# A change to a kernel

A Trainium2 kernel in Tile for eight cores. Each change is traced through the code before it is run; then its result is given, and at the end why.

## The inputs

From the reference program:

~~~python
kernel_name = 'mk_macaron_d1_jaxref_r8_93d57e'
_drawn_inputs = setup_float32
def setup_float32(seed: int=0):
    np.random.seed(seed)
    _w = jnp.asarray
    def _L0_attn_setup():
        import jax, jax.numpy as jnp
        import numpy as np
        B, L, IN_DIM = (4, 256, 128)
        H, D = (16, 64)
        OUT_DIM = 128
        key = jax.random.key(0)
        k1, k2, k3 = jax.random.split(key, 3)
        inputs = jax.random.normal(k1, (B, L, IN_DIM), dtype=jnp.float32)
        W_qkv = jax.random.normal(k2, (IN_DIM, 3 * H * D), dtype=jnp.float32) * IN_DIM ** (-0.5)
        W_out = jax.random.normal(k3, (H * D, OUT_DIM), dtype=jnp.float32) * (H * D) ** (-0.5)
        return {'inputs': inputs, 'W_qkv': W_qkv, 'W_out': W_out}
    _L0_attn_in = _L0_attn_setup()
    def _L0_ffn_setup():
        import jax, jax.numpy as jnp
        import numpy as np
        E, K = (8, 4)
        B, S, D = (4, 128, 128)
        H = D * 2 * 4 // 3
        def _swiglu(u, w1, w2, w3):
            h = jnp.einsum('...d,hd->...h', u, w1)
            v = jnp.einsum('...d,hd->...h', u, w2)
            return jnp.einsum('...h,dh->...d', jax.nn.sigmoid(h) * h * v, w3)
        key = jax.random.key(0)
        ks = jax.random.split(key, 9)
        std = 0.02
        return {'x': jax.random.normal(ks[0], (B, S, D), jnp.float32), 'Wg': jax.random.normal(ks[1], (E, D), jnp.float32) * std, 'routing_bias': jnp.zeros((E,), jnp.float32), 'W1': jax.random.normal(ks[2], (E, H, D), jnp.float32) * std, 'W2': jax.random.normal(ks[3], (E, H, D), jnp.float32) * std, 'W3': jax.random.normal(ks[4], (E, D, H), jnp.float32) * std, 'Ws1': jax.random.normal(ks[5], (H, D), jnp.float32) * std, 'Ws2': jax.random.normal(ks[6], (H, D), jnp.float32) * std, 'Ws3': jax.random.normal(ks[7], (D, H), jnp.float32) * std}
    _L0_ffn_in = _L0_ffn_setup()
    _d = {'L0_attn_inputs': _L0_attn_in['inputs'], 'L0_attn_W_qkv': _L0_attn_in['W_qkv'], 'L0_attn_W_out': _L0_attn_in['W_out'], 'L0_ffn_Wg': _L0_ffn_in['Wg'], 'L0_ffn_routing_bias': _L0_ffn_in['routing_bias'], 'L0_ffn_W1': _L0_ffn_in['W1'], 'L0_ffn_W2': _L0_ffn_in['W2'], 'L0_ffn_W3': _L0_ffn_in['W3'], 'L0_ffn_Ws1': _L0_ffn_in['Ws1'], 'L0_ffn_Ws2': _L0_ffn_in['Ws2'], 'L0_ffn_Ws3': _L0_ffn_in['Ws3']}
    _x0 = _d['L0_attn_inputs']
    _d['L0_attn_inputs'] = jax.random.normal(jax.random.fold_in(jax.random.key(0), 1), (4, 512, 128), dtype=_x0.dtype)
    del _x0
    return _d
def setup_float32(seed=0):
    import zlib
    import numpy as np
    out = dict(_drawn_inputs(seed))
    spreads = {'L0_ffn_routing_bias': (0.0, 0.8)}
    factors = {'L0_ffn_Wg': 8.0,
     'L0_ffn_W1': 8.0,
     'L0_ffn_W2': 8.0,
     'L0_ffn_W3': 8.0,
     'L0_ffn_Ws1': 6.105,
     'L0_ffn_Ws2': 6.013,
     'L0_ffn_Ws3': 6.045}
    for name, (base, spread) in spreads.items():
        noise = np.random.default_rng([zlib.crc32(name.encode()), seed]).standard_normal(out[name].shape)
        drawn = base * np.exp(spread * noise) if base else spread * noise
        out[name] = jnp.asarray(drawn.astype(out[name].dtype))
    for name, factor in factors.items():
        out[name] = (out[name] * factor).astype(out[name].dtype)
    return out
def setup_inputs():
    return {k: jnp.asarray(v).astype(jnp.bfloat16) for k, v in setup_float32(0).items()}
~~~

## The kernel

This version passes the check below. Parts that the changes do not touch are left out, as marked.

~~~python
import numpy as np
import concourse.bass as bass
import concourse.tile as tile
from concourse import mybir
from concourse.masks import make_identity
from concourse.libnrt import PhysicalAddress, get_dma_mask_from_physical
F32, BF16, I32 = mybir.dt.float32, mybir.dt.bfloat16, mybir.dt.int32
ACT = mybir.ActivationFunctionType
ALU = mybir.AluOpType
AX = mybir.AxisListType
ENG = mybir.EngineType
GROUP = [list(range(8))]
H = 341
C, CS = 115, 113
OWN = (CS, CS, C)
W2O, W3O, WP = C + 1, 2 * C + 2, 2 * C + 2 + 128
def input_shard_spec():
    every = ("core_a", "core_b", "hbm")
    return {
        "L0_attn_inputs": (("core_a", "core_b"), "hbm", None),
        "L0_attn_W_out": ("hbm", None),
        "L0_ffn_W1": (every, None, None),
        "L0_ffn_W2": (every, None, None),
        "L0_ffn_W3": (every, None, None),
    }
def mask_table():
    return np.triu(np.ones((128, 128), np.float32))
def kernel(tc, ins, outs):
    nc = tc.nc
    ins = {k: v[tuple(slice(None) for _ in v.shape)] for k, v in ins.items()}
    out = outs[0][:, :, :]
    with (
        tc.sbuf_pool(name="const", bufs=1) as const,
        tc.psum_pool(name="ps", bufs=1) as ps,
    ):
        k = Kernel()
        k.tc, k.nc, k.ins, k.out, k.const, k.ps = tc, nc, ins, out, const, ps
        k.every = [const.tile([128, 8, WP], BF16, name=f"every{c}") for c in range(3)]
        k.xrecv = [const.tile([128, 128], BF16, name=f"xrecv{t}") for t in range(2)]
        k.yrecv = [const.tile([128, 128], BF16, name=f"yrecv{t}") for t in range(2)]
        k.orecv = [const.tile([128, 8, 128], BF16, name=f"orecv{t}") for t in range(2)]
        with tc.collective(
            replica_groups=GROUP,
            shared_outs=[e[:] for e in k.every + k.xrecv + k.yrecv + k.orecv],
            sems=9,
        ) as cc:
            k.cc = cc
            k.s_w, k.s_x, k.s_y, k.s_o = cc.sems[0:3], cc.sems[3:5], cc.sems[5:7], cc.sems[7:9]
            with tc.manual_schedule(engines={ENG.PE, ENG.Activation, ENG.DVE, ENG.Pool, ENG.SP}):
                k.run()
BIAS = {'weights': -0.9, 'ln a': 8.1, 'shared': 1.8, 'gate a': 7.9, 'xw 0': 4.3, 'ffn a0': 10.9, 'xw 1': -1.9, 'ffn a1': -6.5, 'G': 4.3, 'ln b0': 1.9, 'ln b1': -6.7, 'u 0': 5.3, 'v 0': -6.0, 'u 1': -14.8, 'v 1': 0.2, 'A1 0': -5.4, 'A1 1': -1.9, 'A2 0': 3.4, 'A2 1': 1.7, 'A3 0': 7.9, 'A3 1': 10.9, 'B1 0': 8.4, 'B1 1': 6.6, 'B2 0': 5.4, 'B2 1': 1.0, 'B3 0': 5.9, 'B3 1': -1.0, 'B4 0': 6.9, 'B4 1': 6.9, 'o 0': 4.3, 'o 1': 11.5, 'ln c0': 11.2, 'ln c1': 8.7, 'gate c0': 11.7, 'ffn c0': 3.1, 'gate c1': 0.9, 'ffn c1': -0.5}
class Task:
    __slots__ = ("eng", "dur", "fn", "deps", "succ", "banks", "at", "lat", "rank", "i", "start", "end", "used", "group")
    def __init__(self, i, eng, dur, fn, banks, at, lat):
        self.i, self.eng, self.dur, self.fn, self.banks, self.at, self.lat = i, eng, dur, fn, banks, at, lat
        self.deps, self.succ, self.rank = set(), set(), None
        self.start = self.end = self.used = None
class Plan:
    LAT = {"pe": 0.19, "dve": 0.15, "act": 0.17, "pool": 0.15, "sp": 0.1}
    def __init__(self, banks):
        self.tasks, self.readers, self.writers, self.ready = [], {}, {}, {}
        self.banks, self.users, self.B = banks, {}, {}
        self.group = ""
    def arrives(self, key, at):
        self.ready[key] = at
    def add(self, eng, dur, fn, r=(), w=(), acc=(), bank=(), at=0.0, lat=None):
        t = Task(len(self.tasks), eng, dur, fn, tuple(bank), at, lat)
        t.group = self.group
        for k in r:
            t.at = max(t.at, self.ready.get(k, 0.0))
            t.deps |= set(self.writers.get(k, ()))
            self.readers.setdefault(k, []).append(t)
        for k in acc:
            t.deps |= set(self.readers.get(k, ()))
            self.writers.setdefault(k, []).append(t)
        for k in w:
            t.deps |= set(self.readers.get(k, ())) | set(self.writers.get(k, ()))
            self.writers[k], self.readers[k] = [t], []
        t.deps.discard(t)
        for b in t.banks:
            self.users.setdefault(b, []).append(t)
        self.tasks.append(t)
        return t
    def latency(self, a, b):
        if a.lat is not None:
            return a.lat
        if a.used == "pe" and b.eng == "pe":
            return 0.0
        return self.LAT[a.used]
    def rank(self):
        for t in self.tasks:
            for d in t.deps:
                d.succ.add(t)
        for t in reversed(self.tasks):
            dur = min(t.dur.values()) if isinstance(t.dur, dict) else t.dur
            lat = t.lat if t.lat is not None else 0.17
            t.rank = dur + max((n.rank + lat for n in t.succ), default=0.0)
        for t in self.tasks:
            t.rank += BIAS.get(t.group, 0.0)
    def run(self, free, heat=None):
        self.rank()
        free = dict(free)
# ... lines 103 to 105 left out
        left = {b: len(u) for b, u in self.users.items()}
# ... lines 107 to 109 left out
        while cand:
# ... lines 111 to 156 left out
            for n in t.succ:
                waiting[n] -= 1
                if not waiting[n]:
                    cand.append(n)
        assert all(t.start is not None for t in self.tasks)
# ... lines 162 to 170 left out
def dve_ps(n):
    return (64 + n) / 960
def act_ps(n):
    return 0.051 + n / 1200
def cols(n, k=1):
    return k * (n * 0.000513 + 0.003)
class Kernel:
    def pair_put(self, dst, src, sem):
        for arm in self.tc.SwitchCoreId([ENG.Pool], n=128):
            me = arm.pa.phys
            to = PhysicalAddress.from_phys(me ^ 1)
            mask = get_dma_mask_from_physical(me, me ^ 1)
            self.cc.remote_dma(dst, src, remote_sem=sem, pid=to.pnc, routing_id=to.rid, dma_engine_mask=mask)
    def f32(self, key):
        return self.plan.B[key]
    def b16(self, key):
        return self.plan.B[key][:].bitcast(BF16)
    def layernorm(self, x, xk, t, tag, rstd):
        nc, add = self.nc, self.plan.add
        st = self.sb([128, 6], F32, f"st{tag}")
# ... lines 191 to 207 left out
    def newton(self, mv, rs, tag):
        nc, add = self.nc, self.plan.add
# ... lines 210 to 218 left out
        def steps():
            g.tensor_scalar(out=rs[:].bitcast(I32), in0=z[:], scalar1=-1.0, scalar2=float(0x5F3759DF),
                            op0=ALU.mult, op1=ALU.add)
            for _ in range(2):
                g.tensor_tensor(out=q[:], in0=rs[:], in1=rs[:], op=ALU.mult)
                g.tensor_tensor(out=q[:], in0=q[:], in1=v[:], op=ALU.mult)
                g.tensor_scalar(out=q[:], in0=q[:], scalar1=-0.5, scalar2=1.5, op0=ALU.mult, op1=ALU.add)
                g.tensor_tensor(out=rs[:], in0=rs[:], in1=q[:], op=ALU.mult)
        add("pool", 2.4, steps, r=[f"nz{tag}", f"nv{tag}"], w=[f"rs{tag}"])
    def router(self, xT, xk, tag, scale, wt):
        nc, add = self.nc, self.plan.add
        n = len(xT)
        gate, top, ex, sel, th, den = (
            self.sb([128, n, 8], F32, f"{m}{tag}") for m in ("gate", "top", "ex", "sel", "th", "den"))
        tot = self.sb([128, n], F32, f"tot{tag}")
        gk = f"gp{tag}"
        def gates():
            for t in range(n):
                nc.tensor.matmul(self.f32(gk)[:, t * 8:t * 8 + 8], lhsT=xT[t], rhs=self.wgT[:], start=True, stop=True)
        def tops():
            for t in range(n):
                nc.vector.max(out=top[:, t, :], in_=gate[:, t, :])
        def k(m):
            return m + tag
        add("pe", 0.03 * n, gates, r=xk + ["wgT"], w=[gk], bank=[gk])
        add("dve", 0.085, lambda: nc.vector.tensor_tensor(
            out=gate[:], in0=self.f32(gk)[:, 0:8 * n].rearrange("p (t e) -> p t e", t=n),
            in1=self.biasb[:].unsqueeze(1).to_broadcast([128, n, 8]), op=ALU.add),
            r=[gk, "biasb"], w=[k("gate")], bank=[gk])
        add("dve", 0.077 * n, tops, r=[k("gate")], w=[k("top")])
        add("dve", 0.085, lambda: nc.vector.tensor_tensor(
            out=ex[:], in0=gate[:], in1=top[:, :, 0:1].to_broadcast([128, n, 8]), op=ALU.subtract),
            r=[k("gate"), k("top")], w=[k("ex")])
        add("dve", 0.085, lambda: nc.vector.tensor_tensor(
            out=sel[:], in0=gate[:], in1=top[:, :, 3:4].to_broadcast([128, n, 8]), op=ALU.is_ge),
            r=[k("gate"), k("top")], w=[k("sel")])
        add("act", 0.107, lambda: nc.scalar.activation(out=th[:], in_=ex[:], func=ACT.Tanh, scale=0.5),
            r=[k("ex"), "tab"], w=[k("th")])
        add("dve", 0.077, lambda: nc.vector.tensor_scalar(
            out=den[:], in0=th[:], scalar1=-1.0, scalar2=1.0, op0=ALU.mult, op1=ALU.add), r=[k("th")], w=[k("den")])
        add("dve", 0.13, lambda: nc.vector.reciprocal(out=den[:], in_=den[:]), r=[k("den")], w=[k("dinv")])
        add("dve", 0.085, lambda: nc.vector.scalar_tensor_tensor(
            out=ex[:], in0=th[:], scalar=1.0, in1=den[:], op0=ALU.add, op1=ALU.mult),
            r=[k("th"), k("dinv"), k("ex")], w=[k("e")])
        add("dve", 0.085, lambda: nc.vector.tensor_tensor(out=sel[:], in0=sel[:], in1=ex[:], op=ALU.mult),
            r=[k("sel"), k("e")], w=[k("se")])
        add("dve", 0.085, lambda: nc.vector.tensor_reduce(out=tot[:], in_=sel[:], axis=AX.X, op=ALU.add),
            r=[k("se")], w=[k("tot")])
        add("dve", 0.081, lambda: nc.vector.reciprocal(out=tot[:], in_=tot[:]), r=[k("tot")], w=[k("rtot")])
        add("dve", 0.13, lambda: nc.vector.scalar_tensor_tensor(
            out=wt[:], in0=sel[:], scalar=scale, in1=tot[:].unsqueeze(2).to_broadcast([128, n, 8]),
            op0=ALU.mult, op1=ALU.mult), r=[k("se"), k("rtot")], w=[k("w")])
    def wsl(self, e, c, lo, n, rows=128):
        return self.shared[0:rows, c, lo:lo + n] if e < 0 else self.every[c][0:rows, e, lo:lo + n]
    def wkeys(self, unit):
        return sorted({f"shared{c}" if e < 0 else f"every{c}" for e, c in unit})
    def hidden(self, tag, unit, xT, xk, rhs, rk):
        nc, add = self.nc, self.plan.add
        m = len(unit)
        n = m * 128
        s = self.sb([128, 512], BF16, f"s{tag}")
        g = self.sb([128, 512], BF16, f"g{tag}")
        def mm(key, lo, src):
            def fn():
                for i, (e, c) in enumerate(unit):
                    nc.tensor.matmul(self.f32(key)[0:C, i * 128:(i + 1) * 128], lhsT=self.wsl(e, c, lo, C), rhs=src(e),
                                     start=True, stop=True)
            return fn
        a, b = f"h1{tag}", f"h2{tag}"
        add("pe", cols(128, m), mm(a, 0, lambda e: xT), r=[xk] + self.wkeys(unit), w=[a], bank=[a])
        add("act", act_ps(n), lambda: nc.scalar.activation(
            out=s[0:C, 0:n], in_=self.f32(a)[0:C, 0:n], func=ACT.Silu), r=[a, "tab"], w=[f"s{tag}"], bank=[a])
        add("pe", cols(128, m), mm(b, W2O, rhs), r=rk + [a] + self.wkeys(unit), w=[b], bank=[b])
        add("dve", dve_ps(n), lambda: nc.vector.tensor_tensor(
            out=g[0:C, 0:n], in0=s[0:C, 0:n], in1=self.f32(b)[0:C, 0:n], op=ALU.mult),
            r=[f"s{tag}", b], w=[f"g{tag}"], bank=[b])
        return g
    def w3(self, acc, g, gk, unit, sel, last):
        def fn():
            for i in sel:
                e, c = unit[i]
                first = acc not in self.begun
                self.begun.add(acc)
                self.left[acc] -= 1
                self.nc.tensor.matmul(
                    self.f32(acc)[:, 0:128], lhsT=g[0:C, i * 128:(i + 1) * 128],
                    rhs=self.wsl(e, c, W3O, 128, C), start=first, stop=self.left[acc] == 0, skip_group_check=True)
        self.left[acc] = self.left.get(acc, 0) + len(sel)
        self.plan.add("pe", cols(128, len(sel)), fn, r=[gk] + self.wkeys([unit[i] for i in sel]), acc=[acc], bank=[acc])
    def sb(self, shape, dt, name):
        return self.const.tile(shape, dt, name=name)
    def heat(self, bank, n):
        for _ in range(n):
            self.nc.tensor.matmul(bank[:, 0:256], lhsT=self.warm[:, 0:128], rhs=self.warm[:, 0:256],
                                  start=True, stop=True)
    def run(self):
        nc, cc, ins, sb = self.nc, self.cc, self.ins, self.sb
        banks = [self.ps.tile([128, 512], F32, name=f"bank{i}") for i in range(8)]
        plan = self.plan = Plan(banks)
        add = plan.add
        self.begun, self.left = set(), {}
        nc.scalar.preload_act_table_set("natural_log_exp_and_others")
        raw1, raw3 = {}, {}
        for k in "es":
            for m in "12":
                raw1[k + m] = sb([128, 3, 128], BF16, f"raw{k}{m}")
            raw3[k] = sb([128, H], BF16, f"raw{k}3")
        mine = [sb([128, WP], BF16, f"mine{c}") for c in range(3)]
        self.shared = shared = sb([128, 3, WP], BF16, "shared")
        self.warm = sb([128, 512], BF16, "warm")
        nc.vector.memset(self.warm[:], 0.0)
# ... lines 330 to 334 left out
        def rows(w):
            return bass.AP(tensor=w.tensor, offset=w.offset, ap=[[128, C], [CS * 128, 3], [1, 128]])
        x0 = sb([128, 2, 128], BF16, "x0")
        nc.sync.dma_start(out=raw1["e1"][0:C], in_=rows(ins["L0_ffn_W1"][0]))
        nc.scalar.dma_start(out=raw1["e2"][0:C], in_=rows(ins["L0_ffn_W2"][0]))
        nc.sync.dma_start(out=raw3["e"][:], in_=ins["L0_ffn_W3"][0])
        nc.scalar.dma_start(out=x0[:], in_=ins["L0_attn_inputs"][0].rearrange("(t p) d -> p t d", t=2))
        nc.sync.dma_start(out=raw1["s1"][0:C], in_=rows(ins["L0_ffn_Ws1"]))
        nc.sync.dma_start(out=raw1["s2"][0:C], in_=rows(ins["L0_ffn_Ws2"]))
        nc.sync.dma_start(out=raw3["s"][:], in_=ins["L0_ffn_Ws3"])
        plan.arrives("rawe", 3.3)
        plan.arrives("x0", 3.4)
        plan.arrives("raws", 4.8)
        self.ident = ident = sb([128, 128], BF16, "ident")
        make_identity(nc, ident[:])
        wg = sb([8, 128], BF16, "wg")
        nc.gpsimd.dma_start(out=wg[:], in_=ins["L0_ffn_Wg"])
        self.biasb = sb([128, 8], BF16, "biasb")
        nc.gpsimd.dma_start(
            out=self.biasb[:], in_=ins["L0_ffn_routing_bias"].unsqueeze(0).to_broadcast([128, 8]))
        plan.arrives("wg", 4.8)
        plan.arrives("biasb", 5.0)
        half = nc.gpsimd.snap(nc.gpsimd.partition_id() % 2)
        halfv = nc.vector.snap(nc.vector.partition_id() % 2)
        wqkv = sb([128, 3, 512], BF16, "wqkv")
        wv = ins["L0_attn_W_qkv"].rearrange("d (t two c) -> two d t c", t=3, two=2)
        mask = sb([128, 128], BF16, "mask")
        table = nc.inline_tensor(mask_table().astype(mybir.dt.np(BF16)), name="causal_table")
        wo = sb([128, 4, 128], BF16, "wo")
        vaug = sb([128, 4, 8, 65], BF16, "vaug")
        self.wgT = sb([128, 8], BF16, "wgT")
        def prep(k, c, dst, key, engs):
            n = OWN[c]
            pk = f"pw{k}{c}"
            def turn():
                p = self.b16(pk)
                nc.tensor.transpose(p[:, 0:C], raw1[k + "1"][0:C, c, :], ident[0:C, 0:C])
                nc.tensor.transpose(p[:, W2O:W2O + C], raw1[k + "2"][0:C, c, :], ident[0:C, 0:C])
                nc.tensor.transpose(p[0:n, W3O:WP], raw3[k][:, c * CS:c * CS + n], ident[:])
            def out(e):
                copy = nc.vector.tensor_copy if e == "dve" else nc.scalar.copy
                p = self.b16(pk)
                copy(dst[:, 0:W3O].rearrange("p (m n) -> p m n", m=2)[:, :, 0:C],
                     p[:, 0:W3O].rearrange("p (m n) -> p m n", m=2)[:, :, 0:C])
                copy(dst[0:n, W3O:], p[0:n, W3O:WP])
            add("pe", 0.3, turn, r=[f"raw{k}", "ident"], w=[pk], bank=[pk])
            add(None, {e: {"dve": 0.32, "act": 0.4}[e] for e in engs}, out, r=[pk], w=[key], bank=[pk])
        incs = [0, 0, 0]
        def gather(c):
            def fn():
                incs[c] = cc.remote_dma_broadcast_einops(
                    self.every[c][:], mine[c][:], remote_sem=self.s_w[c], repeat="R p f -> S p R f")
            add("pool", 0.1, fn, r=[f"mine{c}"], w=[f"sent{c}"])
        plan.group = "weights"
# ... lines 389 to 391 left out
        def loads():
            nc.gpsimd.dma_start(out=wqkv[:], in_=wv[bass.ds(half, 1)].rearrange("o d t c -> (o d) t c"))
            nc.gpsimd.dma_start(out=mask[:], in_=table[:, :])
            nc.gpsimd.dma_start(out=wo[:], in_=ins["L0_attn_W_out"].rearrange("(c p) d -> p c d", p=128))
            nc.gpsimd.memset(vaug[:, :, :, 64:65], 1.0)
        add("pool", 2.0, loads, r=["sent0", "sent1", "sent2"], w=["loads"])
        for c in range(3):
            add("pool", 0.1, lambda c=c: cc.wait_inc(self.s_w[c], incs[c], acquire=[self.every[c][:]]),
                r=["loads"], w=[f"every{c}"], at=(6.6, 8.7, 10.8)[c])
        plan.arrives("wqkv", 13.2)
        plan.arrives("mask", 13.4)
        plan.arrives("wo", 14.2)
        plan.group = "ln a"
        xT = [sb([128, 128], BF16, f"xTa{t}") for t in range(2)]
# ... lines 406 to 410 left out
        plan.group = "shared"
# ... lines 412 to 417 left out
        plan.group = "gate a"
# ... lines 419 to 424 left out
        def scale_x(t, q):
            key = f"xb{t}{q}"
            wb = sb([128, 512], BF16, f"wb{t}{q}")
            def mm():
                for i in range(4):
                    nc.tensor.matmul(
                        self.f32(key)[:, i * 128:(i + 1) * 128],
                        lhsT=wt[:, t, q * 4 + i:q * 4 + i + 1].to_broadcast([128, 128]),
                        rhs=ident[:], start=True, stop=True)
# ... lines 434 to 455 left out
        plan.group = "G"
        wT = [sb([128, 4, 128], BF16, f"wT{m}") for m in range(2)]
        G = sb([128, 8, 128], BF16, "G")
        for m in range(2):
            def turn(m=m):
                for c in range(4):
                    nc.tensor.transpose(
                        self.b16(f"wt{m}")[:, c * 128:(c + 1) * 128], wqkv[:, m, c * 128:(c + 1) * 128], ident[:])
# ... lines 464 to 467 left out
        for a in range(2):
            def mm(a=a):
                for c in range(4):
                    nc.tensor.matmul(
                        self.f32(f"gm{a}")[:, c * 128:(c + 1) * 128], lhsT=wT[0][a * 64:(a + 1) * 64, c, :],
                        rhs=wT[1][a * 64:(a + 1) * 64, c, :], start=True, stop=True, skip_group_check=True)
# ... lines 474 to 478 left out
        xa = [sb([128, 2, 128], BF16, f"xa{t}") for t in range(2)]
        xsend = [sb([128, 128], BF16, f"xsend{t}") for t in range(2)]
        def exchange(kind, t, dst, src, sem):
            add("pool", 0.35, lambda: self.pair_put(dst, src, sem), r=[f"{kind}send{t}"], w=[f"{kind}put{t}"], lat=0.4)
            add("pool", 0.1, lambda: cc.wait_inc(sem, 16, acquire=[dst]), r=[f"{kind}put{t}"], w=[f"{kind}recv{t}"])
        for t in range(2):
            plan.group = f"ln b{t}"
# ... lines 486 to 495 left out
        uT = [sb([128, 8, 2, 128], BF16, f"uT{t}") for t in range(2)]
        onorm = [sb([128, 2, 8, 64], BF16, f"onorm{t}") for t in range(2)]
        oT = [sb([128, 4, 2, 128], BF16, f"oT{t}") for t in range(2)]
        x2 = sb([128, 2, 128], F32, "x2")
        both = {"act": act_ps(512), "dve": dve_ps(512)}
        def u_mm(t, p):
            key = f"u{t}{p}"
            def mm():
                for i in range(2):
                    nc.tensor.matmul(self.f32(key)[:, i * 256:(i + 1) * 256], lhsT=G[:, 2 * p + i, :],
                                     rhs=xa[t][:].rearrange("p s n -> p (s n)"), start=True, stop=True)
            add("pe", cols(256, 2), mm, r=[f"xa{t}", "G0", "G1"], w=[key], bank=[key])
            add(None, both, lambda e: self.copy(
                e, uT[t][:, 2 * p:2 * p + 2].rearrange("p h s n -> p (h s n)"), self.f32(key)[:]),
                r=[key], w=[f"uT{t}{p}"], bank=[key])
        def v_mm(s, t):
            key = f"v{s}{t}"
            add("pe", cols(512), lambda: nc.tensor.matmul(
                self.f32(key)[:], lhsT=xa[t][:, s, :], rhs=wqkv[:, 2, :], start=True, stop=True),
                r=[f"xa{t}", "wqkv", "loads"], w=[key], bank=[key])
            add(None, both, lambda e: self.copy(
                e, vaug[:, 2 * s + t, :, 0:64], self.f32(key)[:].rearrange("p (h f) -> p h f", h=8)),
                r=[key, "loads"], w=[f"vaug{s}{t}"], bank=[key])
        UNITS = {
# ... lines 520 to 522 left out
        WIDE = ("A1", "B1", "B2")
        MASKED = ("A1", "A2", "B2", "B4")
        def scores(kind, n):
            s, tk, tq = UNITS[kind]
            key = f"{kind}{n}"
            kv = xa[tk][:, s, :]
            P = sb([128, 512], BF16, f"P{key}")
            heads = [2 * n, 2 * n, 2 * n + 1, 2 * n + 1] if kind in WIDE else [4 * n + j for j in range(4)]
            def mm():
                if kind in WIDE:
                    for i in range(2):
                        nc.tensor.matmul(self.f32(key)[:, i * 256:(i + 1) * 256], lhsT=kv,
                                         rhs=uT[tq][:, 2 * n + i, :, :], start=True, stop=True)
                else:
                    nc.tensor.matmul(self.f32(key)[:], lhsT=kv, rhs=uT[tq][:, 4 * n:4 * n + 4, 1, :],
                                     start=True, stop=True)
            add("pe", cols(512), mm, r=[f"xa{tk}"] + sorted({f"uT{tq}{h // 2}" for h in heads}), w=[key], bank=[key])
            add("act", act_ps(512), lambda: nc.scalar.activation(
                out=P[:], in_=self.f32(key)[:], func=ACT.Exp, scale=0.125), r=[key, "tab"], w=[f"P{key}"], bank=[key])
            if kind in MASKED:
                step = 2 if kind in WIDE else 1
                d = P[:].rearrange("p (j n) -> p j n", n=128)[:, 0:4:step, :]
                m = mask[:].unsqueeze(1).to_broadcast([128, 4 // step, 128])
                add(None, {"dve": 0.2, "pool": 0.63} if step == 2 else {"dve": 0.335},
                    lambda e: (nc.vector if e == "dve" else nc.gpsimd).tensor_tensor(out=d, in0=d, in1=m, op=ALU.mult),
                    r=[f"P{key}", "mask", "loads"], w=[f"P{key}m"])
            pk = f"P{key}m" if kind in MASKED else f"P{key}"
            for half_ in range(2):
                pair = heads[2 * half_] // 2
                js = range(4) if kind in WIDE else range(2 * half_, 2 * half_ + 2)
                if kind in WIDE and half_:
                    break
                okey = f"o{tq}{pair}"
                def pv(js=js, okey=okey):
                    for j in js:
                        h, sq = heads[j], (j % 2 if kind in WIDE else 1)
                        o = self.f32(okey)[:, 0:260].rearrange("p (i s f) -> p i s f", i=2, s=2)
                        first = okey not in self.begun
                        self.begun.add(okey)
                        nc.tensor.matmul(
                            o[:, h % 2, sq, :], lhsT=P[:, j * 128:(j + 1) * 128], rhs=vaug[:, 2 * s + tk, h, :],
                            start=first, stop=True, skip_group_check=True)
                add("pe", 0.066 * len(js), pv, r=[pk, f"vaug{s}{tk}"], acc=[okey], bank=[okey])
        def norm(t, p):
            okey = f"o{t}{p}"
            r = sb([128, 2, 2], F32, f"r{t}{p}")
            def o():
                return self.f32(okey)[:, 0:260].rearrange("p (i s f) -> p i s f", i=2, s=2)
            add("dve", 0.09, lambda: nc.vector.reciprocal(out=r[:], in_=o()[:, :, :, 64]),
                r=[okey], w=[f"r{t}{p}"], bank=[okey])
            add("dve", 0.335, lambda: nc.vector.tensor_tensor(
                out=onorm[t][:, :, 2 * p:2 * p + 2, :].rearrange("p s h f -> p h s f"), in0=o()[:, :, :, 0:64],
                in1=r[:].unsqueeze(3).to_broadcast([128, 2, 2, 64]), op=ALU.mult),
                r=[okey, f"r{t}{p}"], w=[f"on{t}{p}"], bank=[okey])
        def o_turn(t, g):
            key = f"ot{t}{g}"
            def mm():
                for c in range(2):
                    for s in range(2):
                        j = c * 2 + s
                        nc.tensor.transpose(
                            self.b16(key)[:, j * 128:(j + 1) * 128],
                            onorm[t][:, s, 4 * g + 2 * c:4 * g + 2 * c + 2, :].rearrange("p h f -> p (h f)"), ident[:])
            add("pe", cols(128, 4), mm, r=[f"on{t}{2 * g}", f"on{t}{2 * g + 1}"], w=[key], bank=[key])
            add(None, {"act": act_ps(512), "dve": 0.33}, lambda e: self.copy(
                e, oT[t][:, 2 * g:2 * g + 2].rearrange("p c s n -> p (c s n)"), self.b16(key)[:, 0:512]),
                r=[key], w=[f"oT{t}{g}"], bank=[key])
        ysend = [sb([128, 128], BF16, f"ysend{t}") for t in range(2)]
        x1y = [sb([128, 128], F32, f"x1y{t}") for t in range(2)]
        def project(t):
            key = f"y{t}"
            def mm(g):
                for c in (2 * g, 2 * g + 1):
                    for s in range(2):
                        nc.tensor.matmul(
                            self.f32(key)[:, s * 128:(s + 1) * 128], lhsT=oT[t][:, c, s, :], rhs=wo[:, c, :],
                            start=(c == 0 and s == 0), stop=(c == 3), skip_group_check=True)
            add("pe", cols(128, 4), lambda: mm(0), r=[f"oT{t}0", "wo", "loads"], w=[f"ya{t}"], bank=[key])
            add("pe", cols(128, 4), lambda: mm(1), r=[f"oT{t}1", f"ya{t}"], w=[key], bank=[key])
            add("dve", 0.2, lambda: nc.vector.tensor_copy(
                ysend[t][:], self.f32(key)[:, bass.ds(128 - halfv * 128, 128)]),
                r=[key], w=[f"ysend{t}"], bank=[key])
            exchange("y", t, self.yrecv[t][:], ysend[t][:], self.s_y[t])
            add("dve", 0.2, lambda: nc.vector.tensor_tensor(
                out=x1y[t][:], in0=self.f32(key)[:, bass.ds(halfv * 128, 128)], in1=x1[:, t, :], op=ALU.add),
                r=[key, f"x1{t}"], w=[f"x1y{t}"], bank=[key])
            add("dve", 0.2, lambda: nc.vector.tensor_tensor(
                out=x2[:, t, :], in0=x1y[t][:], in1=self.yrecv[t][:], op=ALU.add),
                r=[f"x1y{t}", f"yrecv{t}"], w=[f"x2{t}"])
        for t in range(2):
            plan.group = f"u {t}"
            for p in range(4):
                u_mm(t, p)
            plan.group = f"v {t}"
            for s in range(2):
                v_mm(s, t)
        for kind in UNITS:
            for n in range(4 if kind in WIDE else 2):
                plan.group = f"{kind} {n // 2 if kind in WIDE else n}"
                scores(kind, n)
        for t in range(2):
            plan.group = f"o {t}"
            for p in range(4):
                norm(t, p)
            for g in range(2):
                o_turn(t, g)
            project(t)
        xT2 = [sb([128, 128], BF16, f"xTc{t}") for t in range(2)]
        w2 = [sb([128, 1, 8], F32, f"wtc{t}") for t in range(2)]
        for t in range(2):
            plan.group = f"ln c{t}"
            self.layernorm(x2, f"x2{t}", t, f"c{t}", "act" if t == 0 else "pool")
            add("dve", 0.13, lambda t=t: nc.vector.tensor_copy(xT2[t][:], self.b16(f"ltc{t}")[:, 0:128]),
                r=[f"ltc{t}"], w=[f"xTc{t}"], bank=[f"ltc{t}"])
            if t == 0:
                add("act", 1.283, lambda: nc.scalar.preload_act_table_set("silu_and_others"), w=["tab"])
        chunks = [(e, c) for e in range(-1, 8) for c in range(3)]
        units = [chunks[i:i + 4] for i in range(0, 27, 4)]
        ysum = sb([128, 2, 128], F32, "ysum")
        ypool = sb([128, 2, 128], F32, "ypool")
        xo = [sb([128, 128], BF16, f"xo{t}") for t in range(2)]
        def finish(t, e):
            acc = f"accc{t}{e}"
            w = w2[t][:, 0, e:e + 1]
            wk = f"wc{t}"
            if e < 0:
                add("dve", 0.2, lambda: nc.vector.scalar_tensor_tensor(
                    out=ysum[:, t, :], in0=self.f32(acc)[:, 0:128], scalar=0.5, in1=x2[:, t, :],
                    op0=ALU.mult, op1=ALU.add), r=[acc, f"x2{t}"], w=[f"ysum{t}"], bank=[acc])
            elif e < 5:
                wy = ypool[:, t, :] if e == 0 else sb([128, 128], F32, f"wy{t}{e}")[:]
                yk = f"ypool{t}" if e == 0 else f"wy{t}{e}"
                add("act", 0.25, lambda: nc.scalar.activation(
                    out=wy, in_=self.f32(acc)[:, 0:128], func=ACT.Copy, scale=w), r=[acc, wk], w=[yk], bank=[acc])
                if e:
                    add("pool", 0.35, lambda: nc.gpsimd.tensor_tensor(
                        out=ypool[:, t, :], in0=ypool[:, t, :], in1=wy, op=ALU.add), r=[yk], w=[f"ypool{t}"])
            else:
                if e == 7:
                    add("dve", 0.2, lambda: nc.vector.tensor_tensor(
                        out=ysum[:, t, :], in0=ysum[:, t, :], in1=ypool[:, t, :], op=ALU.add),
                        r=[f"ypool{t}"], w=[f"ysum{t}"])
                add("dve", 0.26, lambda: nc.vector.scalar_tensor_tensor(
                    out=xo[t][:] if e == 7 else ysum[:, t, :], in0=self.f32(acc)[:, 0:128], scalar=w,
                    in1=ysum[:, t, :], op0=ALU.mult, op1=ALU.add),
                    r=[acc, wk], w=[f"ysum{t}"] + ([f"xo{t}"] if e == 7 else []), bank=[acc])
        for t in range(2):
            plan.group = f"gate c{t}"
            self.router([xT2[t][:]], [f"xTc{t}"], f"c{t}", 0.5, w2[t])
            for u, unit in enumerate(units):
                plan.group = f"ffn c{t}"
                tag = f"c{t}{u}"
                g = self.hidden(tag, unit, xT2[t][:], f"xTc{t}", lambda e, t=t: xT2[t][:], [f"xTc{t}"])
                for e in sorted({e for e, _ in unit}):
                    sel = [i for i, (e_, _) in enumerate(unit) if e_ == e]
                    self.w3(f"accc{t}{e}", g, f"g{tag}", unit, sel, False)
            for e in range(-1, 8):
                finish(t, e)
            self.output(t, xo[t])
        plan.run({"pe": 0.4, "dve": 1.0, "act": 1.7, "pool": 3.4, "sp": 5.0}, self.heat)
    def copy(self, e, dst, src):
        (self.nc.scalar.copy if e == "act" else self.nc.vector.tensor_copy)(dst, src)
    def output(self, t, xo):
        nc, cc, add = self.nc, self.cc, self.plan.add
        dst = self.orecv[t]
        incs = []
        add("pool", 0.1, lambda: incs.append(cc.remote_dma_broadcast_einops(
            dst[:], xo[:], remote_sem=self.s_o[t], repeat="R p f -> S p R f")), r=[f"xo{t}"], w=[f"oput{t}"], lat=1.4)
        add("pool", 0.1, lambda: cc.wait_inc(self.s_o[t], incs[0], acquire=[dst[:]]), r=[f"oput{t}"], w=[f"orecv{t}"])
        ov = self.out.rearrange("g (two t p) d -> t p (g two) d", two=2, t=2)[t]
        add("sp", 0.7, lambda: nc.sync.dma_start(out=ov[:, 0:4, :], in_=dst[:, 0:4, :]), r=[f"orecv{t}"], w=[f"od{t}"])
        add("act", 0.1, lambda: nc.scalar.dma_start(out=ov[:, 4:8, :], in_=dst[:, 4:8, :]), r=[f"orecv{t}"], w=[f"oe{t}"])
~~~

## The check

Each version is built for the chip and then run in the instruction-level simulator with its race detector on. The run must end, and the outputs must be finite and agree with the reference within bounds. A version can fail by a data race, a semaphore race, a deadlock, NaN or inf, wrong values, a read of memory that it has not written, or a refusal by the build. The simulator fills memory that was never written with NaN and refuses most reads of bytes that still belong to an earlier tile. Tile gives a tile its slot at its first write; tiles of one tag take their slots in the order in which the code first writes them, while other ready work may be reordered; a deadlock over slots is found when the kernel is built.

## Change 1, to the kernel above

~~~diff
--- before.py
+++ after.py
@@ -25,6 +25,13 @@
     }
 def mask_table():
     return np.triu(np.ones((128, 128), np.float32))
+def far_table():
+    q = np.arange(128)[:, None, None]
+    own = np.arange(4)[None, :, None] * 128
+    t, s, n = np.meshgrid(np.arange(2), np.arange(2), np.arange(128), indexing="ij")
+    kv = ((2 * s + t) * 128 + n).reshape(1, 1, 512)
+    return np.where(kv <= own + q, 0.0, -1e30).astype(np.float32)
+SUMS = (1e-20, 1e20)
 def kernel(tc, ins, outs):
     nc = tc.nc
     ins = {k: v[tuple(slice(None) for _ in v.shape)] for k, v in ins.items()}
@@ -34,18 +41,23 @@
         tc.psum_pool(name="ps", bufs=1) as ps,
     ):
         k = Kernel()
+        k.tiles = {}
         k.tc, k.nc, k.ins, k.out, k.const, k.ps = tc, nc, ins, out, const, ps
         k.every = [const.tile([128, 8, WP], BF16, name=f"every{c}") for c in range(3)]
         k.xrecv = [const.tile([128, 128], BF16, name=f"xrecv{t}") for t in range(2)]
         k.yrecv = [const.tile([128, 128], BF16, name=f"yrecv{t}") for t in range(2)]
         k.orecv = [const.tile([128, 8, 128], BF16, name=f"orecv{t}") for t in range(2)]
+        k.badrecv = const.tile([128, 8, 2], BF16, name="badrecv")
+        k.yall = [const.tile([128, 8, 128], BF16, name=f"yall{t}") for t in range(2)]
+        k.oagain = [const.tile([128, 8, 128], BF16, name=f"oagain{t}") for t in range(2)]
         with tc.collective(
             replica_groups=GROUP,
-            shared_outs=[e[:] for e in k.every + k.xrecv + k.yrecv + k.orecv],
-            sems=9,
+            shared_outs=[e[:] for e in k.every + k.xrecv + k.yrecv + k.orecv + [k.badrecv] + k.yall + k.oagain],
+            sems=14,
         ) as cc:
             k.cc = cc
             k.s_w, k.s_x, k.s_y, k.s_o = cc.sems[0:3], cc.sems[3:5], cc.sems[5:7], cc.sems[7:9]
+            k.s_bad, k.s_yall, k.s_oagain = cc.sems[9], cc.sems[10:12], cc.sems[12:14]
             with tc.manual_schedule(engines={ENG.PE, ENG.Activation, ENG.DVE, ENG.Pool, ENG.SP}):
                 k.run()
 BIAS = {'weights': -0.9, 'ln a': 8.1, 'shared': 1.8, 'gate a': 7.9, 'xw 0': 4.3, 'ffn a0': 10.9, 'xw 1': -1.9, 'ffn a1': -6.5, 'G': 4.3, 'ln b0': 1.9, 'ln b1': -6.7, 'u 0': 5.3, 'v 0': -6.0, 'u 1': -14.8, 'v 1': 0.2, 'A1 0': -5.4, 'A1 1': -1.9, 'A2 0': 3.4, 'A2 1': 1.7, 'A3 0': 7.9, 'A3 1': 10.9, 'B1 0': 8.4, 'B1 1': 6.6, 'B2 0': 5.4, 'B2 1': 1.0, 'B3 0': 5.9, 'B3 1': -1.0, 'B4 0': 6.9, 'B4 1': 6.9, 'o 0': 4.3, 'o 1': 11.5, 'ln c0': 11.2, 'ln c1': 8.7, 'gate c0': 11.7, 'ffn c0': 3.1, 'gate c1': 0.9, 'ffn c1': -0.5}
@@ -285,7 +297,7 @@
                                      start=True, stop=True)
             return fn
         a, b = f"h1{tag}", f"h2{tag}"
-        add("pe", cols(128, m), mm(a, 0, lambda e: xT), r=[xk] + self.wkeys(unit), w=[a], bank=[a])
+        add("pe", cols(128, m), mm(a, 0, lambda e: xT), r=[xk] + rk[1:] + self.wkeys(unit), w=[a], bank=[a])
         add("act", act_ps(n), lambda: nc.scalar.activation(
             out=s[0:C, 0:n], in_=self.f32(a)[0:C, 0:n], func=ACT.Silu), r=[a, "tab"], w=[f"s{tag}"], bank=[a])
         add("pe", cols(128, m), mm(b, W2O, rhs), r=rk + [a] + self.wkeys(unit), w=[b], bank=[b])
@@ -306,7 +318,9 @@
         self.left[acc] = self.left.get(acc, 0) + len(sel)
         self.plan.add("pe", cols(128, len(sel)), fn, r=[gk] + self.wkeys([unit[i] for i in sel]), acc=[acc], bank=[acc])
     def sb(self, shape, dt, name):
-        return self.const.tile(shape, dt, name=name)
+        if name not in self.tiles:
+            self.tiles[name] = self.const.tile(shape, dt, name=name)
+        return self.tiles[name]
     def heat(self, bank, n):
         for _ in range(n):
             self.nc.tensor.matmul(bank[:, 0:256], lhsT=self.warm[:, 0:128], rhs=self.warm[:, 0:256],
@@ -315,8 +329,9 @@
         nc, cc, ins, sb = self.nc, self.cc, self.ins, self.sb
         banks = [self.ps.tile([128, 512], F32, name=f"bank{i}") for i in range(8)]
         plan = self.plan = Plan(banks)
-        add = plan.add
         self.begun, self.left = set(), {}
+        def add(*a, **kw):
+            return self.plan.add(*a, **kw)
         nc.scalar.preload_act_table_set("natural_log_exp_and_others")
         raw1, raw3 = {}, {}
         for k in "es":
@@ -355,7 +370,11 @@
         plan.arrives("wg", 4.8)
         plan.arrives("biasb", 5.0)
         half = nc.gpsimd.snap(nc.gpsimd.partition_id() % 2)
-        halfv = nc.vector.snap(nc.vector.partition_id() % 2)
+        pidv = nc.vector.partition_id()
+        halfv = nc.vector.snap(pidv % 2)
+        other = pidv // 2 * 2 + (1 - halfv)
+        ones = sb([128, 128], BF16, "ones")
+        nc.vector.memset(ones[:], 1.0)
         wqkv = sb([128, 3, 512], BF16, "wqkv")
         wv = ins["L0_attn_W_qkv"].rearrange("d (t two c) -> two d t c", t=3, two=2)
         mask = sb([128, 128], BF16, "mask")
@@ -563,16 +582,17 @@
                             o[:, h % 2, sq, :], lhsT=P[:, j * 128:(j + 1) * 128], rhs=vaug[:, 2 * s + tk, h, :],
                             start=first, stop=True, skip_group_check=True)
                 add("pe", 0.066 * len(js), pv, r=[pk, f"vaug{s}{tk}"], acc=[okey], bank=[okey])
+        rall = sb([128, 2, 4, 4], F32, "rall")
         def norm(t, p):
             okey = f"o{t}{p}"
-            r = sb([128, 2, 2], F32, f"r{t}{p}")
+            r = rall[:, t, p, :].rearrange("p (i s) -> p i s", i=2)
             def o():
                 return self.f32(okey)[:, 0:260].rearrange("p (i s f) -> p i s f", i=2, s=2)
-            add("dve", 0.09, lambda: nc.vector.reciprocal(out=r[:], in_=o()[:, :, :, 64]),
+            add("dve", 0.09, lambda: nc.vector.reciprocal(out=r, in_=o()[:, :, :, 64]),
                 r=[okey], w=[f"r{t}{p}"], bank=[okey])
             add("dve", 0.335, lambda: nc.vector.tensor_tensor(
                 out=onorm[t][:, :, 2 * p:2 * p + 2, :].rearrange("p s h f -> p h s f"), in0=o()[:, :, :, 0:64],
-                in1=r[:].unsqueeze(3).to_broadcast([128, 2, 2, 64]), op=ALU.mult),
+                in1=r.unsqueeze(3).to_broadcast([128, 2, 2, 64]), op=ALU.mult),
                 r=[okey, f"r{t}{p}"], w=[f"on{t}{p}"], bank=[okey])
         def o_turn(t, g):
             key = f"ot{t}{g}"
@@ -589,7 +609,14 @@
                 r=[key], w=[f"oT{t}{g}"], bank=[key])
         ysend = [sb([128, 128], BF16, f"ysend{t}") for t in range(2)]
         x1y = [sb([128, 128], F32, f"x1y{t}") for t in range(2)]
-        def project(t):
+        def exchange_all(t):
+            incs = []
+            add("pool", 0.3, lambda: incs.append(cc.remote_dma_broadcast_einops(
+                self.yall[t][:], ysend[t][:], remote_sem=self.s_yall[t], repeat="R p f -> S p R f")),
+                r=[f"ysend{t}"], w=[f"yput{t}"], lat=1.4)
+            add("pool", 0.1, lambda: cc.wait_inc(self.s_yall[t], incs[0], acquire=[self.yall[t][:]]),
+                r=[f"yput{t}"], w=[f"yrecv{t}"])
+        def project(t, safe):
             key = f"y{t}"
             def mm(g):
                 for c in (2 * g, 2 * g + 1):
@@ -602,12 +629,16 @@
             add("dve", 0.2, lambda: nc.vector.tensor_copy(
                 ysend[t][:], self.f32(key)[:, bass.ds(128 - halfv * 128, 128)]),
                 r=[key], w=[f"ysend{t}"], bank=[key])
-            exchange("y", t, self.yrecv[t][:], ysend[t][:], self.s_y[t])
+            if safe:
+                exchange_all(t)
+            else:
+                exchange("y", t, self.yrecv[t][:], ysend[t][:], self.s_y[t])
+            yr = self.yall[t][:, bass.ds(other, 1), :].rearrange("p o n -> p (o n)") if safe else self.yrecv[t][:]
             add("dve", 0.2, lambda: nc.vector.tensor_tensor(
                 out=x1y[t][:], in0=self.f32(key)[:, bass.ds(halfv * 128, 128)], in1=x1[:, t, :], op=ALU.add),
                 r=[key, f"x1{t}"], w=[f"x1y{t}"], bank=[key])
             add("dve", 0.2, lambda: nc.vector.tensor_tensor(
-                out=x2[:, t, :], in0=x1y[t][:], in1=self.yrecv[t][:], op=ALU.add),
+                out=x2[:, t, :], in0=x1y[t][:], in1=yr, op=ALU.add),
                 r=[f"x1y{t}", f"yrecv{t}"], w=[f"x2{t}"])
         for t in range(2):
             plan.group = f"u {t}"
@@ -624,9 +655,109 @@
             plan.group = f"o {t}"
             for p in range(4):
                 norm(t, p)
+        plan.group = "check"
+        bad = self.check(rall, ones)
+        self.attention_end(o_turn, project, x2, False)
+        plan.run({"pe": 0.4, "dve": 1.0, "act": 1.7, "pool": 3.4, "sp": 5.0}, self.heat)
+        n_bad = nc.values_load(bad[0:1, 0:1], min_val=0, max_val=1)
+        with self.tc.If(n_bad > 0):
+            self.plan = Plan(banks)
+            self.begun, self.left = set(), {}
+            add("act", 1.283, lambda: nc.scalar.preload_act_table_set("natural_log_exp_and_others"), w=["tab"])
+            self.safe_attention(xa, uT, vaug, onorm)
+            self.attention_end(o_turn, project, x2, True)
+            self.plan.run(dict.fromkeys(("pe", "dve", "act", "pool", "sp"), 0.0))
+    def check(self, rall, ones):
+        nc, cc, sb, add = self.nc, self.cc, self.sb, self.plan.add
+        lim = sb([128, 32], F32, "lim")
+        off = sb([128, 32], BF16, "off")
+        badsend = sb([128, 2], BF16, "badsend")
+        top = sb([1, 1], F32, "badtop")
+        bad = sb([1, 1], I32, "bad")
+        rv = rall[:].rearrange("p t q j -> p (t q j)")
+        add("pool", 0.3, lambda: nc.gpsimd.tensor_scalar(
+            out=lim[:], in0=rv, scalar1=SUMS[0], scalar2=SUMS[1], op0=ALU.max, op1=ALU.min),
+            r=[f"r{t}{p}" for t in range(2) for p in range(4)], w=["lim"])
+        add("dve", 0.1, lambda: nc.vector.tensor_tensor(out=off[:], in0=lim[:], in1=rv, op=ALU.not_equal),
+            r=["lim"], w=["off"])
+        add("pe", 0.06, lambda: nc.tensor.matmul(
+            self.f32("bad")[:, 0:32], lhsT=ones[:], rhs=off[:], start=True, stop=True),
+            r=["off"], w=["badsum"], bank=["bad"])
+        add("dve", 0.1, lambda: nc.vector.tensor_reduce(
+            out=badsend[:], in_=self.f32("bad")[:, 0:32].rearrange("p (t j) -> p t j", t=2), op=ALU.max, axis=AX.X),
+            r=["badsum"], w=["badsend"], bank=["bad"])
+        incs = []
+        add("pool", 0.1, lambda: incs.append(cc.remote_dma_broadcast_einops(
+            self.badrecv[:], badsend[:], remote_sem=self.s_bad, repeat="R p f -> S p R f")),
+            r=["badsend"], w=["badput"], lat=1.4)
+        add("pool", 0.1, lambda: cc.wait_inc(self.s_bad, incs[0], acquire=[self.badrecv[:]]),
+            r=["badput"], w=["badrecv"])
+        add("dve", 0.1, lambda: nc.vector.tensor_reduce(
+            out=top[:], in_=self.badrecv[0:1].rearrange("p r t -> p (r t)"), op=ALU.max, axis=AX.X), r=["badrecv"], w=["badtop"])
+        add("dve", 0.07, lambda: nc.vector.tensor_scalar(
+            out=bad[:], in0=top[:], scalar1=0.0, scalar2=None, op0=ALU.is_gt), r=["badtop"], w=["bad"])
+        return bad
+    def safe_attention(self, xa, uT, vaug, onorm):
+        nc, sb, add = self.nc, self.sb, self.plan.add
+        neg = sb([128, 4, 512], BF16, "neg")
+        table = nc.inline_tensor(far_table().astype(mybir.dt.np(BF16)), name="far_table")
+        add("sp", 1.0, lambda: nc.sync.dma_start(out=neg[:], in_=table[:, :, :]), w=["neg"])
+        S = [sb([128, 512], F32, f"safeS{i}") for i in range(2)]
+        P = [sb([128, 512], BF16, f"safeP{i}") for i in range(2)]
+        PT = [sb([128, 4, 128], BF16, f"safePT{i}") for i in range(2)]
+        top = [sb([128, 1], F32, f"safetop{i}") for i in range(2)]
+        r = [sb([128, 1], F32, f"safer{i}") for i in range(2)]
+        def one(t, s, h, i):
+            n = 2 * s + t
+            ok, tk, ov = f"sS{t}{s}{h}", f"sT{t}{s}{h}", f"sO{t}{s}{h}"
+            def scores():
+                for tk_ in range(2):
+                    nc.tensor.matmul(
+                        self.f32(ok)[:, tk_ * 256:(tk_ + 1) * 256], lhsT=uT[t][:, h, s, :],
+                        rhs=xa[tk_][:].rearrange("p s n -> p (s n)"), start=True, stop=True)
+            def turn():
+                for j in range(4):
+                    nc.tensor.transpose(self.b16(tk)[:, j * 128:(j + 1) * 128], P[i][:, j * 128:(j + 1) * 128], self.ident[:])
+            def pv():
+                for j in range(4):
+                    nc.tensor.matmul(self.f32(ov)[:, 0:65], lhsT=PT[i][:, j, :], rhs=vaug[:, 2 * (j % 2) + j // 2, h, :],
+                                     start=j == 0, stop=j == 3)
+            add("pe", 0.3, scores, w=[ok, f"turn{i}"], bank=[ok])
+            add("dve", 0.6, lambda: nc.vector.tensor_tensor(
+                out=S[i][:], in0=self.f32(ok)[:], in1=neg[:, n, :], op=ALU.add), r=[ok, "neg"], w=[f"S{i}"], bank=[ok])
+            add("dve", 0.6, lambda: nc.vector.tensor_reduce(out=top[i][:], in_=S[i][:], op=ALU.max, axis=AX.X),
+                r=[f"S{i}"], w=[f"top{i}"])
+            add("dve", 0.1, lambda: nc.vector.tensor_scalar(
+                out=top[i][:], in0=top[i][:], scalar1=-0.125, scalar2=None, op0=ALU.mult),
+                r=[f"top{i}"], w=[f"top{i}"])
+            add("act", 0.5, lambda: nc.scalar.activation(
+                out=P[i][:], in_=S[i][:], func=ACT.Exp, bias=top[i][:], scale=0.125),
+                r=[f"S{i}", f"top{i}", "tab"], w=[f"P{i}"])
+            add("pe", 0.4, turn, r=[f"P{i}"], w=[tk], bank=[tk])
+            add("act", 0.5, lambda: nc.scalar.copy(PT[i][:].rearrange("p j n -> p (j n)"), self.b16(tk)[:, 0:512]),
+                r=[tk], w=[f"PT{i}"], bank=[tk])
+            add("pe", 0.3, pv, r=[f"PT{i}"], w=[ov], bank=[ov])
+            add("dve", 0.1, lambda: nc.vector.reciprocal(out=r[i][:], in_=self.f32(ov)[:, 64:65]),
+                r=[ov], w=[f"r{i}"], bank=[ov])
+            add("dve", 0.2, lambda: nc.vector.tensor_scalar(
+                out=onorm[t][:, s, h, :], in0=self.f32(ov)[:, 0:64], scalar1=r[i][:], scalar2=None, op0=ALU.mult),
+                r=[ov, f"r{i}", f"turn{i}"], w=[f"on{t}{h // 2}{h}{s}"], bank=[ov])
+        i = 0
+        for t in range(2):
+            for h in range(8):
+                for s in range(2):
+                    one(t, s, h, i % 2)
+                    i += 1
+            for p in range(4):
+                add("dve", 0.1, lambda: None, r=[f"on{t}{p}{2 * p + a}{s}" for a in range(2) for s in range(2)],
+                    w=[f"on{t}{p}"])
+    def attention_end(self, o_turn, project, x2, safe):
+        nc, sb, add, plan = self.nc, self.sb, self.plan.add, self.plan
+        for t in range(2):
+            plan.group = f"o {t}"
             for g in range(2):
                 o_turn(t, g)
-            project(t)
+            project(t, safe)
         xT2 = [sb([128, 128], BF16, f"xTc{t}") for t in range(2)]
         w2 = [sb([128, 1, 8], F32, f"wtc{t}") for t in range(2)]
         for t in range(2):
@@ -668,27 +799,28 @@
                     r=[acc, wk], w=[f"ysum{t}"] + ([f"xo{t}"] if e == 7 else []), bank=[acc])
         for t in range(2):
             plan.group = f"gate c{t}"
-            self.router([xT2[t][:]], [f"xTc{t}"], f"c{t}", 0.5, w2[t])
+            after = [] if not safe else ["xo0"] if t else [f"on1{p}" for p in range(4)]
+            self.router([xT2[t][:]], [f"xTc{t}"] + after, f"c{t}", 0.5, w2[t])
             for u, unit in enumerate(units):
                 plan.group = f"ffn c{t}"
                 tag = f"c{t}{u}"
-                g = self.hidden(tag, unit, xT2[t][:], f"xTc{t}", lambda e, t=t: xT2[t][:], [f"xTc{t}"])
+                g = self.hidden(tag, unit, xT2[t][:], f"xTc{t}", lambda e, t=t: xT2[t][:], [f"xTc{t}"] + after)
+                after = [f"g{tag}"] if safe else []
                 for e in sorted({e for e, _ in unit}):
                     sel = [i for i, (e_, _) in enumerate(unit) if e_ == e]
                     self.w3(f"accc{t}{e}", g, f"g{tag}", unit, sel, False)
             for e in range(-1, 8):
                 finish(t, e)
-            self.output(t, xo[t])
-        plan.run({"pe": 0.4, "dve": 1.0, "act": 1.7, "pool": 3.4, "sp": 5.0}, self.heat)
+            self.output(t, xo[t], *((self.oagain, self.s_oagain) if safe else (self.orecv, self.s_o)))
     def copy(self, e, dst, src):
         (self.nc.scalar.copy if e == "act" else self.nc.vector.tensor_copy)(dst, src)
-    def output(self, t, xo):
+    def output(self, t, xo, recv, sem):
         nc, cc, add = self.nc, self.cc, self.plan.add
-        dst = self.orecv[t]
+        dst = recv[t]
         incs = []
         add("pool", 0.1, lambda: incs.append(cc.remote_dma_broadcast_einops(
-            dst[:], xo[:], remote_sem=self.s_o[t], repeat="R p f -> S p R f")), r=[f"xo{t}"], w=[f"oput{t}"], lat=1.4)
-        add("pool", 0.1, lambda: cc.wait_inc(self.s_o[t], incs[0], acquire=[dst[:]]), r=[f"oput{t}"], w=[f"orecv{t}"])
+            dst[:], xo[:], remote_sem=sem[t], repeat="R p f -> S p R f")), r=[f"xo{t}"], w=[f"oput{t}"], lat=1.4)
+        add("pool", 0.1, lambda: cc.wait_inc(sem[t], incs[0], acquire=[dst[:]]), r=[f"oput{t}"], w=[f"orecv{t}"])
         ov = self.out.rearrange("g (two t p) d -> t p (g two) d", two=2, t=2)[t]
         add("sp", 0.7, lambda: nc.sync.dma_start(out=ov[:, 0:4, :], in_=dst[:, 0:4, :]), r=[f"orecv{t}"], w=[f"od{t}"])
         add("act", 0.1, lambda: nc.scalar.dma_start(out=ov[:, 4:8, :], in_=dst[:, 4:8, :]), r=[f"orecv{t}"], w=[f"oe{t}"])
~~~

### Trace

1. Hunks in order.
 - `far_table` and `SUMS`: a [128,4,512] constant and two limits.
 - `kernel`: `k.tiles`, new shared tiles `badrecv` [128,8,2], `yall`, `oagain`; `sems` 9 to 14, new slices 9, 10:12, 12:14.
 - `hidden`: the first matmul also reads `rk[1:]`.
 - `sb`: caches tiles by name.
 - `run`: `add` goes through `self.plan`; `pidv`, `other`, `ones`.
 - `norm`: reciprocals move to slices of `rall` [128,2,4,4].
 - `project(t, safe)`, `exchange_all`.
 - `check`, `values_load`, `tc.If`, `safe_attention`.
 - `attention_end` holds the old tail; `output` takes the buffer and semaphore.

2. Semaphores. `cc.sems[9]`, `[10:12]`, `[12:14]` give indices 9, 10-11 and 12-13; with the old 0-8 that is 14 disjoint semaphores. Each new one has one broadcast and one `wait_inc`. No earlier increment can meet the wait on `s_bad`, and the buffer it acquires, `badrecv`, has no other writer. The y and o paths in the branch use their own semaphores, so the counts of `s_y` and `s_o` are unaffected by whether the branch is taken.

3. Does the cache in `sb` merge two tiles that had to be separate? Printed names: `P{key}` gives PA10..PB41; `hidden` gives sc00..sc16 and gc00..gc16; the router gives gatec0, topc0 and so on; safe ones begin with "safe", apart from neg; the check has lim, off, badsend, badtop, bad. For t=0, t=1 and each unit these differ. Second calls happen only in the branch, with the same shape and dtype. The names inside `layernorm` and `newton` are partly left out; nothing printed collides.

4. `rall`. norm(0,0) writes `rall[:,0,0,:]`, bytes 0-15 of each partition; norm(0,3) bytes 48-63; norm(1,3) bytes 112-127. The view `p (i s) -> p i s` with i=2 gives [128,2,2], matching `o()[:, :, :, 64]`. All 32 floats are written before `lim` reads them, because that task reads r{t}{p} for all eight pairs. No byte is unwritten, and the multiply broadcasts [128,2,2,1] to 64 as before.

5. Check arithmetic. GpSimd clips `rv` in SBUF, which it can reach. DVE compares `lim` with `rv`: equal values give 0.0 in bf16, exactly. The matmul has ones [128,128] and off [128,32], both bf16, with 32 fp32 columns in one bank, `start=True`. `ones` is written by the memset at the head of `run`. DVE reduces the [128,2,16] view to [128,2]; the output is bf16 in SBUF, so the 4-byte PSUM write rule does not apply. The operation is max, so there is no low-precision sum, and counts of 0 are exact. Bank key "bad" has two users, the matmul and the reduce, and the second reads "badsum"; the PE write and DVE read are ordered.

6. Broadcast. `badsend` [128,2] goes into `badrecv` [128,8,2] through the einops pattern already used for `xo`. Pool waits for the full increment; DVE then reads `badrecv[0:1]` as [1,16], reduces to [1,1], and `is_gt` writes int32 0 or 1. Each of the eight slots has one sender, so the 16 elements of partition 0 have landed before the read. Can Pool block for ever? Every core runs the same order, "badput" precedes "badrecv" by key, and the send depends only on local attention and the already completed x exchange. No cycle appears.

7. Is the branch taken on these inputs? Each causal row contains its own diagonal key. To leave the range, an entire sum of exponentials must drop below 1e-20 or rise above 1e20, a scaled score near 46 in magnitude. Inputs are layer-normalized and weights are scaled by 128 to the power -0.5, so scaled scores are a few units. All flags are 0, n_bad is 0 on all cores, and even otherwise the broadcast makes all cores decide alike.

8. Order around the If. `bad` is written by DVE in the first plan; `values_load` follows in code and reads that tile, so a tracked dependency orders the loads. min 0 and max 1 hold.

9. The branch must still build. Closures `o_turn`, `project`, `exchange` call `self.plan.add`, which after the reassignment is the new plan, and `f32` looks up `self.plan.B`, also new. `begun` and `left` are reset, so the first accumulating matmul gets `start=True` again. `other`: pid 0 gives 1, pid 3 gives 2, pid 7 gives 6; bounds 0..7 fit the 8 slots of `yall`. `neg` [128,4,512] bf16 is written by an SP DMA keyed "neg". On column order, table column t*256+s*128+n equals the score layout, and j=3 picks `vaug` 2*1+1=3, which is right. `turn{i}` makes each head wait for the earlier use of its buffers. `on{t}{p}{h}{s}` keys match the joining tasks.

10. Bank starvation in the second plan: each head needs three banks in turn, two heads are alive at a time, at most six. The `after` lists hold the router behind `on1*` for t=0 and behind `xo0` for t=1; later units wait for the preceding `g`. Part of `Plan.run` is left out, so the exact choice is not judged; no printed dependency forms a ring.

11. `hidden` with `rk[1:]`: for the c calls in the first plan `rk` is one key, since `after` is empty, so nothing is added. For the a calls the list is left out; at worst a later start.

12. First-plan tail. `attention_end(..., False)` repeats the old sequence: o_turn twice, project, ln c, tables, ffn, output to `orecv` with `s_o`. Norms for both t are now added before it, but the keys still order `on` before `oT`. `tab` is reloaded after all its readers: the silu write depends on every Exp. The output DMAs write the same halves of `ov`. The second output inside the branch would overwrite them, but it is not executed here.

13. Space: yall and oagain 8 KiB, neg 4 KiB, safeS 4 KiB, P and PT 4 KiB, the rest under 1 KiB; about 21 KiB. The prior total cannot be formed fully, but `every` is 17280 bytes and the visible rest does not approach the roughly 208 KiB the Trainium skill leaves usable.

14. Forecast: no printed line gives a fault. The riskiest new access is the read of `badrecv` into the branch register; it is closed by `cc.wait_inc(self.s_bad, incs[0], acquire=[self.badrecv[:]])` and the "badrecv" key. The remaining risk is the build of the untaken branch. A pass is expected.

Verdict before the run: it passes the check (chance of passing: 75 in 100).

### Result

The version passed the check.

## Why change 1 passed

A near version read memory that it had not written, or went out of bounds:

~~~text
concourse.bass_interp.WorkerFailure: Worker process crashed during simulation: 1 (exit code 1), 2 (exit code 1), 3 (exit code 1), 4 (exit code 1)
Worker 1 raised RuntimeError: Attempt to read data for sbuf tensor badsend_279 (id: 147) accessed memory that's partially uninitialized
(The other workers' errors are in this exception's `raised`, and on stderr.)
~~~

From that version to this one:

~~~diff
--- before.py
+++ after.py
@@ -685,5 +685,5 @@
             r=["off"], w=["badsum"], bank=["bad"])
         add("dve", 0.1, lambda: nc.vector.tensor_reduce(
-            out=badsend[:, 0:1], in_=self.f32("bad")[:, 0:32], op=ALU.max, axis=AX.X),
+            out=badsend[:], in_=self.f32("bad")[:, 0:32].rearrange("p (t j) -> p t j", t=2), op=ALU.max, axis=AX.X),
             r=["badsum"], w=["badsend"], bank=["bad"])
         incs = []
@@ -694,5 +694,5 @@
             r=["badput"], w=["badrecv"])
         add("dve", 0.1, lambda: nc.vector.tensor_reduce(
-            out=top[:], in_=self.badrecv[0:1, :, 0], op=ALU.max, axis=AX.X), r=["badrecv"], w=["badtop"])
+            out=top[:], in_=self.badrecv[0:1].rearrange("p r t -> p (r t)"), op=ALU.max, axis=AX.X), r=["badrecv"], w=["badtop"])
         add("dve", 0.07, lambda: nc.vector.tensor_scalar(
             out=bad[:], in0=top[:], scalar1=0.0, scalar2=None, op0=ALU.is_gt), r=["badtop"], w=["bad"])
~~~

The likeliest place to break was the send of the check's flag. `badsend` is a [128, 2] tile, and `remote_dma_broadcast_einops` with `badsend[:]` as source reads both columns of every partition. The version that passed fills both: the reduce takes `self.f32("bad")[:, 0:32].rearrange("p (t j) -> p t j", t=2)`, shape [128,2,16], to [128,2] with `out=badsend[:]`.

The near version wrote only `out=badsend[:, 0:1]`, while its source tile stayed two columns wide. Column 1 was never written, so the simulator refused the read: "sbuf tensor badsend_279 ... partially uninitialized". The message names the tile; that the reader is the broadcast is likely, as the printed lines show no other reader of `badsend`. The deciding rule comes from the message and the check: every byte that a broadcast like this one, with `repeat=` and an SBUF tile as source, reads must have been written.

On the receiving side, `wait_inc` itself holds no engine. Its `acquire=[self.badrecv[:]]` makes this core's later DVE read of `self.badrecv[0:1]` wait for the whole count, 16 from eight pushes of 2, so all 16 elements of partition 0 have landed.

On a chip. No chip run of this version is shown, and a pass in the simulator leaves that open.

The trace in hindsight. Step 5 decided it: "DVE reduces the [128,2,16] view to [128,2]"; step 6 followed the full [128, 2] source, without naming a half-written `badsend` as the risk.

Step 6 is false in "Pool waits for the full increment": by default `wait_inc` executes nothing, and the later DVE read of `badrecv` waits for the count.

Step 10's bound of six holds for the heads: `one` uses three bank keys in a chain, and `turn{i}`, which its `scores` task writes and its last task reads, holds the next head of the same i until that last task is done, so at most two heads are alive. Bank choice in `Plan.run` is left out.

Steps 3, 10 and 11 touched left-out lines and said so. The pass settles that the branch builds; its arithmetic was not run if, as step 7 argues, the flag is 0.

To carry over. When a change broadcasts a small new tile, compare the columns its producer writes with the columns the send reads, and find the `acquire=` that covers the receiver's read.
